# Rebalancing the attention setup phase: score-weight folding on GpSimd, all adjacency casts on VectorE, four projection banks, and a new order of setup work on ScalarE, GpSimd, VectorE and TensorE

A Trainium2 kernel in raw Bass, reviewed for correctness before it was run.

## The reference

~~~python
import numpy as np
import jax
import jax.numpy as jnp
def _softmax(x, axis=-1):
    return jax.nn.softmax(x, axis=axis)
def _gelu(x):
    return jax.nn.gelu(x, approximate=True)
def _silu(x):
    return jax.nn.silu(x)
def _sigmoid(x):
    return jax.nn.sigmoid(x)
def _layernorm(x, axis=-1, eps=1e-05):
    m = jnp.mean(x, axis=axis, keepdims=True)
    v = jnp.var(x, axis=axis, keepdims=True)
    return (x - m) / jnp.sqrt(v + eps)
def _scatter_add(tgt, idx, src, axis=0):
    return tgt.at[idx].add(src)
def _segment_sum(src, seg, n):
    return jax.ops.segment_sum(src, seg, n)
kernel_name = 'mk_adj_ffn_d1_adj_r2_437445'
def setup_inputs(seed: int=0):
    np.random.seed(seed)
    _w = jnp.asarray
    def _rec_inputs():
        import jax
        import jax.numpy as jnp
        _gk = jax.random.key(seed)
        x = -0.0002928 + 1 * jax.random.normal(jax.random.fold_in(_gk, 1), (2048, 512), jnp.float32)
        _a = jax.random.bernoulli(jax.random.fold_in(_gk, 2), 0.0078125, (2048, 2048))
        _af = _a.astype(jnp.float32)
        adj = _af
        return (x, adj)
    x, adj = _rec_inputs()
    def _L0_gnn_setup():
        import jax, jax.numpy as jnp
        import numpy as np
        N = 2048
        D_IN = 512
        H = 16
        DH = D_IN // H
        ALPHA = 0.2
        MASK_VAL = -65500.0
        key = jax.random.key(seed)
        ks = jax.random.split(key, 7)
        x = jax.random.normal(ks[0], (N, D_IN), dtype=jnp.float32)
        adj = jax.random.randint(ks[1], (N, N), 0, 2).astype(jnp.float32)
        s = 1.0 / np.sqrt(D_IN)
        W_seq = jax.random.normal(ks[2], (D_IN, D_IN), dtype=jnp.float32) * s
        a1 = jax.random.normal(ks[3], (DH,), dtype=jnp.float32) / np.sqrt(DH)
        a2 = jax.random.normal(ks[4], (DH,), dtype=jnp.float32) / np.sqrt(DH)
        W_out = jax.random.normal(ks[5], (D_IN, D_IN), dtype=jnp.float32) * s
        b_out = jax.random.normal(ks[6], (D_IN,), dtype=jnp.float32) * 0.01
        return {'x': x, 'adj': adj, 'W_seq': W_seq, 'a1': a1, 'a2': a2, 'W_out': W_out, 'b_out': b_out}
    _L0_gnn_all = _L0_gnn_setup()
    _L0_gnn_in = {k: v for k, v in _L0_gnn_all.items() if k in ('W_seq', 'a1', 'a2', 'W_out', 'b_out')}
    del _L0_gnn_all
    def _L0_ffn_setup():
        import jax, jax.numpy as jnp
        import numpy as np
        DIM = 512
        LATENT = 256
        INTER = 256
        SHARED = 2048
        E = 8
        TOPK = 2
        NGROUP = 2
        TOPKG = 1
        NORM_TOPK = True
        SCALE = 1.0
        B, S = (2, 512)
        def relu2(x):
            r = jnp.maximum(x, 0.0)
            return r * r
        key = jax.random.key(seed)
        ks = jax.random.split(key, 8)
        def w(k, shape, std=0.02):
            return jax.random.normal(k, shape, dtype=jnp.float32) * std
        return {'x': jax.random.normal(ks[0], (B, S, DIM), dtype=jnp.float32), 'gate': w(ks[1], (E, DIM)), 'corr_bias': jnp.zeros((E,), jnp.float32), 'w1': w(ks[2], (E, INTER, LATENT)), 'w2': w(ks[3], (E, LATENT, INTER)), 'fc1_w': w(ks[4], (LATENT, DIM)), 'fc2_w': w(ks[5], (DIM, LATENT)), 'up_w': w(ks[6], (SHARED, DIM)), 'down_w': w(ks[7], (DIM, SHARED))}
    _L0_ffn_all = _L0_ffn_setup()
    _L0_ffn_in = {k: v for k, v in _L0_ffn_all.items() if k in ('gate', 'corr_bias', 'w1', 'w2', 'fc1_w', 'fc2_w', 'up_w', 'down_w')}
    del _L0_ffn_all
    return {'x': x, 'adj': adj, 'L0_gnn_W_seq': _L0_gnn_in['W_seq'], 'L0_gnn_a1': _L0_gnn_in['a1'], 'L0_gnn_a2': _L0_gnn_in['a2'], 'L0_gnn_W_out': _L0_gnn_in['W_out'], 'L0_gnn_b_out': _L0_gnn_in['b_out'], 'L0_ffn_gate': _L0_ffn_in['gate'], 'L0_ffn_corr_bias': _L0_ffn_in['corr_bias'], 'L0_ffn_w1': _L0_ffn_in['w1'], 'L0_ffn_w2': _L0_ffn_in['w2'], 'L0_ffn_fc1_w': _L0_ffn_in['fc1_w'], 'L0_ffn_fc2_w': _L0_ffn_in['fc2_w'], 'L0_ffn_up_w': _L0_ffn_in['up_w'], 'L0_ffn_down_w': _L0_ffn_in['down_w']}
def reference(x, adj, L0_gnn_W_seq, L0_gnn_a1, L0_gnn_a2, L0_gnn_W_out, L0_gnn_b_out, L0_ffn_gate, L0_ffn_corr_bias, L0_ffn_w1, L0_ffn_w2, L0_ffn_fc1_w, L0_ffn_fc2_w, L0_ffn_up_w, L0_ffn_down_w):
    import jax
    import jax.numpy as jnp
    def _L0_gnn_ref(x, adj, W_seq, a1, a2, W_out, b_out):
        import jax, jax.numpy as jnp
        import numpy as np
        N = 2048
        D_IN = 512
        H = 16
        DH = D_IN // H
        ALPHA = 0.2
        MASK_VAL = -65500.0
        seq = (x @ W_seq).reshape(N, H, DH)
        score1 = jnp.einsum('nhd,d->hn', seq, a1)
        score2 = jnp.einsum('nhd,d->hn', seq, a2)
        scores = score1[:, :, None] + score2[:, None, :]
        scores = jax.nn.leaky_relu(scores, negative_slope=ALPHA)
        scores = scores + (1.0 - adj)[None, :, :] * MASK_VAL
        attn = jax.nn.softmax(scores, axis=-1)
        hidden = jnp.einsum('hij,jhd->ihd', attn, seq).reshape(N, D_IN)
        hidden = hidden @ W_out + b_out
        return jax.nn.elu(hidden)
    def _L0_ffn_ref(x, gate, corr_bias, w1, w2, fc1_w, fc2_w, up_w, down_w):
        import jax, jax.numpy as jnp
        import numpy as np
        DIM = 512
        LATENT = 256
        INTER = 256
        SHARED = 2048
        E = 8
        TOPK = 2
        NGROUP = 2
        TOPKG = 1
        NORM_TOPK = True
        SCALE = 1.0
        B, S = (2, 512)
        def relu2(x):
            r = jnp.maximum(x, 0.0)
            return r * r
        Bv, Sv, D = x.shape
        xf = x.reshape(-1, D)
        N = xf.shape[0]
        scores = jax.nn.sigmoid(xf.astype(jnp.float32) @ gate.T)
        sfc = scores + corr_bias
        gs = E // NGROUP
        if NGROUP > 1:
            group_scores = jax.lax.top_k(sfc.reshape(N, NGROUP, gs), 2)[0].sum(-1)
            gidx = jax.lax.top_k(group_scores, TOPKG)[1]
            gmask = jnp.zeros((N, NGROUP), sfc.dtype).at[jnp.arange(N)[:, None], gidx].set(1.0)
            smask = jnp.repeat(gmask, gs, axis=1)
            sfc = jnp.where(smask > 0, sfc, 0.0)
        sel = jax.lax.top_k(sfc, TOPK)[1]
        top_scores = jnp.take_along_axis(scores, sel, axis=1)
        if NORM_TOPK:
            top_scores = top_scores / (top_scores.sum(-1, keepdims=True) + 1e-20)
        flat = sel.reshape(-1)
        perm = jnp.argsort(flat, stable=True)
        sorted_eid = flat[perm]
        scores_sorted = top_scores.reshape(-1)[perm]
        tok = perm // TOPK
        lat = xf @ fc1_w.T
        xs = lat[tok]
        out = jnp.zeros_like(xs)
        for e in range(E):
            he = relu2(xs @ w1[e].T) @ w2[e].T
            out = jnp.where((sorted_eid == e)[:, None], he, out)
        out = out * scores_sorted[:, None]
        comb = jnp.zeros((N, LATENT), out.dtype).at[tok].add(out)
        routed = comb @ fc2_w.T * SCALE
        shared = relu2(xf @ up_w.T) @ down_w.T
        return (routed + shared).reshape(Bv, Sv, D)
    x = x + _L0_gnn_ref(_layernorm(x, axis=-1), adj, L0_gnn_W_seq, L0_gnn_a1, L0_gnn_a2, L0_gnn_W_out, L0_gnn_b_out)
    x = x + _L0_ffn_ref(_layernorm(x, axis=-1)[None], L0_ffn_gate, L0_ffn_corr_bias, L0_ffn_w1, L0_ffn_w2, L0_ffn_fc1_w, L0_ffn_fc2_w, L0_ffn_up_w, L0_ffn_down_w)[0]
    return x
_drawn_inputs = setup_inputs
def setup_inputs(seed=0):
    import zlib
    import numpy as np
    out = dict(_drawn_inputs(seed))
    spreads = {'L0_ffn_corr_bias': (0.0, 0.8)}
    factors = {'L0_gnn_b_out': 6.335,
     'L0_ffn_gate': 8.0,
     'L0_ffn_w1': 8.0,
     'L0_ffn_w2': 8.0,
     'L0_ffn_fc1_w': 8.0,
     'L0_ffn_fc2_w': 8.0,
     'L0_ffn_up_w': 8.0,
     'L0_ffn_down_w': 8.0}
    for name, (base, spread) in spreads.items():
        noise = np.random.default_rng([zlib.crc32(name.encode()), seed]).standard_normal(out[name].shape)
        drawn = base * np.exp(spread * noise) if base else spread * noise
        out[name] = jnp.asarray(drawn.astype(out[name].dtype))
    for name, factor in factors.items():
        out[name] = (out[name] * factor).astype(out[name].dtype)
    return out
~~~

## The kernel before

This version passed the check below.

Parts that the change does not touch are left out, as marked.

~~~python
from contextlib import ExitStack
import concourse.bass as bass
from concourse import mybir
f32 = mybir.dt.float32
f16 = mybir.dt.float16
f8 = mybir.dt.float8e4
f32r = mybir.dt.float32r
u8 = mybir.dt.uint8
u32 = mybir.dt.uint32
ALU = mybir.AluOpType
ACT = mybir.ActivationFunctionType
AX = mybir.AxisListType
P = 128
N = 2048
D = 512
H = 16
DH = D // H
T = N // P
KD = D // P
W1 = DH + 1
WD = 2 * W1
WV = 2 * WD
IC = 1024
IT = IC // P
NIC = N // IC
MB = 4
AB = 3
UNITS = H * NIC
DVE_J = 7
E, LAT, INTER, SH = 8, 256, 256, 2048
TC = 512
NC_ = N // TC
TT = TC // P
KL, KI, FS = LAT // P, INTER // P, SH // P
EPS = 1e-5
ALPHA = 0.2
STEEP = 2.0 ** 60
ONE8, NEG8 = 56, 184
VTOP = 2.0 ** 14
def build(nc, x, adjT, w_seq, a1, a2, w_out, b_out, gateT, corr, w1T, w2T, fc1T, fc2T, upT, downT,
          ident_in, lower_in, out):
    s1_dram = nc.dram_tensor("s1_rows", (H, N), f32, kind="Internal").ap()
    x1_dram = nc.dram_tensor("x1_rows", (N, D), f32, kind="Internal").ap()
    w_dram = nc.dram_tensor("expert_weight_rows", (E, N), f32, kind="Internal").ap()
    ctx = ExitStack()
    with ctx:
        def sem(name):
            return ctx.enter_context(nc.semaphore(name))
        bank = [ctx.enter_context(nc.psum_tensor(f"bank{i}", [P, 512], f32)) for i in range(8)]
# ... lines 50 to 52 left out
        WORDS = (nc.sbuf_usable_end - SB0) // 4
        O_ARENA = T * H * W1
        hid_t = place("hid", 0, [O_ARENA])
        arena = place("arena", O_ARENA, [WORDS - O_ARENA])
        def at(off, words, dt=f32):
            v = arena[:, off - O_ARENA:off - O_ARENA + words]
            return v if dt == f32 else v.bitcast(dt)
        O_ADJ, O_V, O_M, O_VS, O_VT, O_S1B, O_SUM = O_ARENA, 16640, 24832, 41216, 43328, 44384, 46432
        O_SMALL = O_SUM + 4 * IT * WD
        adj8 = at(O_ADJ, 8192, f8).rearrange("p (j i) -> p j i", j=T)
        adjw = at(O_ADJ, 8192, u32).rearrange("p (j i) -> p j i", j=T)
        x_sb = at(O_M, 8192).rearrange("p (t d) -> p t d", t=T)
        xnT = at(O_M + 8192, 8192).rearrange("p (k n) -> p k n", k=KD)
        m8 = at(O_M, 16384, f8).rearrange("p (b j i) -> p b j i", b=MB, j=T)
        mu8 = at(O_M, 16384, u8).rearrange("p (b j i) -> p b j i", b=MB, j=T)
        mw = at(O_M, 16384, u32).rearrange("p (b j i) -> p b j i", b=MB, j=T)
        adj_in = hid_t[:, 0:AB * N].rearrange("p (b i) -> p b i", b=AB)
        wseq_sb = hid_t[:, AB * N:AB * N + KD * D].rearrange("p (k n) -> p k n", k=KD)
        hid = hid_t.rearrange("p (t h c) -> p t h c", t=T, h=H)
        v_sb = at(O_V, T * D).rearrange("p (t d) -> p t d", t=T)
        vs = at(O_VS, 2112, f16).rearrange("p (b j c) -> p b j c", b=2, j=T)
        wa_tmp = at(O_VS, KD * D).rearrange("p (a c) -> p a c", c=DH)
        vtmp = at(O_VT, 1056).rearrange("p (j c) -> p j c", j=T)
        s1b = at(O_S1B, 2048).rearrange("p (b i) -> p b i", b=NIC)
        sums = at(O_SUM, 2 * IT * WD).rearrange("p (b t c) -> p b t c", b=2, t=IT)
        scaled = at(O_SUM + 2 * IT * WD, 2 * IT * WD).rearrange("p (b t c) -> p b t c", b=2, t=IT)
        s1T = at(O_SUM, N)[0:H, :]
        top = [O_SMALL]
        def small(words, dt=f32):
            top[0] += words
            assert top[0] <= WORDS
# ... lines 84 to 111 left out
        dve_step, act_step, pool_step = sem("dve_step"), sem("act_step"), sem("pool_step")
        wa_ready, var_ready, std_ready, xn_ready = sem("wa_ready"), sem("var_ready"), sem("std_ready"), sem("xn_ready")
        xt_in_psum, xt_copied, seq_in_psum, v_copied = sem("xt_in_psum"), sem("xt_copied"), sem("seq_in_psum"), sem("v_copied")
        s_in_psum = sem("s_in_psum")
        s_copied, s1t_in_psum, s1t_copied, s1_stored = sem("s_copied"), sem("s1t_in_psum"), sem("s1t_copied"), sem("s1_stored")
        tops_ready, topr_ready, expin_ready, exp_ready = sem("tops_ready"), sem("topr_ready"), sem("expin_ready"), sem("exp_ready")
        s1_staged = [sem("s1_staged_lo"), sem("s1_staged_hi")]
        bn_ready = sem("bn_ready")
        ones_ready, deg_in_psum = sem("ones_ready"), sem("deg_in_psum")
        adj_cast = [sem("adj_cast_dve"), sem("adj_cast_act")]
        SEQ_BANK = [bank[2], bank[3], bank[5]]
        DEG_BANK = [bank[0], bank[1], bank[6], bank[7]]
        def setup_loads(sp):
            for g in range(4):
                sp.dma_start(x_sb[:, 4 * g:4 * g + 4, :],
                             x[512 * g:512 * g + 512, :].rearrange("(t p) d -> p t d", p=P)
                             ).then_inc(x_loaded[g], 16)
            for g in range(4):
                sp.wait_ge(x_loaded[g], 16)
            for n in range(T):
                if n >= AB:
                    sp.wait_ge(adj_cast[(n - AB) % 2], (n - AB) // 2 + 1)
                sp.dma_start(adj_in[:, n % AB, :], adjT[n * P:(n + 1) * P, :]).then_inc(adj_loaded[n % AB], 16)
        def setup_act(act):
            act.dma_start(ident, ident_in[:, :]).then_inc(consts_loaded, 16)
            act.dma_start(a_sb[:, 0, :], a1[None, :].to_broadcast([P, DH])).then_inc(consts_loaded, 16)
            act.dma_start(a_sb[:, 1, :], a2[None, :].to_broadcast([P, DH])).then_inc(consts_loaded, 16)
            act.dma_start(wseq_sb, w_seq.rearrange("(k p) n -> p k n", p=P)).then_inc(wseq_loaded, 16)
            def copy_xt(g):
                for t in range(4 * g, 4 * g + 4):
                    act.wait_ge(xt_in_psum, t + 1)
                    nc.scalar.copy(xnT[:, :, t * P:(t + 1) * P],
                                   bank[t % 2][:, :].rearrange("p (k n) -> p k n", k=KD)).then_inc(xt_copied, 1)
            def copy_v(*tiles):
                for t in tiles:
                    act.wait_ge(seq_in_psum, t + 1)
                    nc.scalar.copy(v_sb[:, t, :], SEQ_BANK[t % 3][:, :]).then_inc(v_copied, 1)
            def cast_adjacency(*tiles):
                for t in tiles:
                    act.wait_ge(adj_loaded[t % AB], 16 * (t // AB + 1))
                    nc.scalar.activation(adj8[:, t, :], adj_in[:, t % AB, :], ACT.Copy, scale=-1.0,
                                         saturate=False).then_inc(adj_cast[1], 1)
            copy_xt(0)
            copy_v(0)
            cast_adjacency(1)
            copy_v(1, 2)
            copy_xt(1)
            copy_xt(2)
            cast_adjacency(3)
            copy_v(3)
            copy_xt(3)
            cast_adjacency(5)
            copy_v(4)
            for c in range(4):
                act.wait_ge(s1t_in_psum, c + 1)
                nc.scalar.copy(s1T[:, c * 512:(c + 1) * 512], bank[c % 2][0:H, :]).then_inc(s1t_copied, 1)
            act.wait_ge(s1t_copied, 4)
            act.dma_start(s1_dram[:, :], s1T).then_inc(s1_stored, 16)
            cast_adjacency(7)
            act.wait_ge(expin_ready, 1)
            nc.scalar.activation(coef.rearrange("p h t c -> p t h c")[:, :, :, 0], zval, ACT.Exp)
            nc.scalar.activation(coef.rearrange("p h t c -> p t h c")[:, :, :, 1], zneg, ACT.Exp)
            nc.scalar.activation(bval, nval, ACT.Exp).then_inc(act_step, 1)
            act.wait_ge(act_step, 1)
            nc.scalar.activation(nval, nval, ACT.Exp, scale=ALPHA).then_inc(exp_ready, 1)
            act.wait_ge(s1_stored, 16)
            for k in range(2):
                act.dma_start(s1b[:, k, :], s1_dram[0:1, k * IC:(k + 1) * IC].to_broadcast([P, IC])).then_inc(s1_staged[k], 16)
            copy_v(5)
            cast_adjacency(9)
            copy_v(6, 7)
            cast_adjacency(11)
            copy_v(8)
            cast_adjacency(13)
            copy_v(9)
            return copy_v, cast_adjacency
        def setup_pool(pool):
            nc.gpsimd.memset(ones16, 1.0).then_inc(ones_ready, 1)
            nc.gpsimd.memset(neg_half, -0.5).then_inc(pool_step, 1)
            pool.wait_ge(pool_step, 1)
            for g in range(4):
                pool.wait_ge(var_ready, g + 1)
                nc.gpsimd.tensor_tensor(rstd[:, 4 * g:4 * g + 4], std[:, 4 * g:4 * g + 4], neg_half,
                                        ALU.pow).then_inc(std_ready, 1)
            for n, cols in enumerate((slice(0, H), slice(H, H + 1))):
                pool.wait_ge(tops_ready, n + 1)
                nc.gpsimd.partition_all_reduce(topr[:, cols], tops[:, cols], P, bass.bass_isa.ReduceOp.max).then_inc(topr_ready, 1)
        def setup_dve(dve):
            steps = [0]
            def step(ins):
                steps[0] += 1
                ins.then_inc(dve_step, 1)
                dve.wait_ge(dve_step, steps[0])
            def layer_norm(g):
                dve.wait_ge(x_loaded[g], 16)
                tiles = range(4 * g, 4 * g + 4)
# ... lines 208 to 213 left out
                nc.vector.tensor_scalar(std[:, 4 * g:4 * g + 4], mv[:, 4 * g:4 * g + 4, 1], EPS, None,
                                        ALU.add).then_inc(var_ready, 1)
                dve.wait_ge(std_ready, g + 1)
                for t in tiles:
                    nc.vector.tensor_scalar(x_sb[:, t, :], x_sb[:, t, :], mv[:, t, 0:1], rstd[:, t:t + 1],
                                            ALU.subtract, ALU.mult).then_inc(xn_ready, 1)
            def cast_adjacency(*tiles):
                for t in tiles:
                    dve.wait_ge(adj_loaded[t % AB], 16 * (t // AB + 1))
                    nc.vector.tensor_scalar(adj8[:, t, :], adj_in[:, t % AB, :], -1.0, None, ALU.mult,
                                            saturate=False).then_inc(adj_cast[0], 1)
            def largest_v(*tiles):
                for t in tiles:
                    dve.wait_ge(v_copied, t + 1)
                    last = nc.vector.reduce_max(vmx[:, t:t + 1], v_sb[:, t, :], AX.X, apply_absolute_value=True)
                return last
            layer_norm(0)
            dve.wait_ge(wseq_loaded, 16)
            dve.wait_ge(consts_loaded, 48)
            for s in range(2):
                step(nc.vector.tensor_tensor(wa_tmp, wseq_sb.rearrange("p k (h d) -> p (k h) d", d=DH),
                                             a_sb[:, s:s + 1, :].to_broadcast([P, KD * H, DH]), ALU.mult))
                step(nc.vector.reduce_sum(wa[:, :, s * H:(s + 1) * H],
                                          wa_tmp.rearrange("p (k h) d -> p k h d", k=KD), AX.X))
            dve.sem_inc(wa_ready, 1)
            layer_norm(1)
            cast_adjacency(0)
            layer_norm(2)
            cast_adjacency(2)
            layer_norm(3)
            cast_adjacency(4)
            cast_adjacency(6)
            dve.wait_ge(s_in_psum, T)
            nc.vector.tensor_copy(s_nat, bank[4][:, :].rearrange("p (t s) -> p t s", t=T)).then_inc(s_copied, 1)
            dve.wait_ge(s_copied, 1)
            nc.vector.reduce_max(tops[:, 0:H], s_nat[:, :, H:].rearrange("p t h -> p h t"), AX.X).then_inc(tops_ready, 1)
            nc.vector.tensor_scalar(neg_s2, s_nat[:, :, H:].rearrange("p t h -> p h t"), -1.0, None, ALU.mult)
            nc.vector.tensor_scalar(step_bias, s_nat[:, :, H:].rearrange("p t h -> p h t"), STEEP, None, ALU.mult)
            dve.wait_ge(topr_ready, 1)
            topb = topr[:, None, 0:H].to_broadcast([P, T, H])
            step(nc.vector.tensor_tensor(zval, s_nat[:, :, 0:H], topb, ALU.add))
            step(nc.vector.tensor_scalar(zneg, zval, -(1 - ALPHA), 0.0, ALU.mult, ALU.min))
            step(nc.vector.tensor_scalar(zval, zval, 1 - ALPHA, 0.0, ALU.mult, ALU.min))
            nc.vector.tensor_tensor(nval, s_nat[:, :, H:], topb, ALU.subtract).then_inc(expin_ready, 1)
            cast_adjacency(8)
            largest_v(0, 1, 2, 3, 4)
            cast_adjacency(10)
            largest_v(5, 6)
            def scale_columns():
                step(largest_v(14, 15))
                nc.vector.reduce_max(tops[:, H:H + 1], vmx, AX.X).then_inc(tops_ready, 1)
                dve.wait_ge(topr_ready, 2)
                step(nc.vector.tensor_scalar(gfac[:, 0:1], topr[:, H:H + 1], 1.0, None, ALU.max))
                step(nc.vector.reciprocal(gfac[:, 1:2], gfac[:, 0:1]))
                step(nc.vector.tensor_scalar(gfac[:, 2:3], gfac[:, 1:2], VTOP, None, ALU.mult))
                step(nc.vector.tensor_scalar(gfac[:, 3:4], gfac[:, 1:2], -VTOP, None, ALU.mult))
                dve.wait_ge(exp_ready, 1)
                step(nc.vector.tensor_scalar(bval, bval, gfac[:, 2:3], None, ALU.mult))
                nc.vector.tensor_scalar(nval, nval, gfac[:, 3:4], None, ALU.mult).then_inc(bn_ready, 1)
            def apply_empty_rows(chunks):
                for c in chunks:
# ... lines 275 to 281 left out
        def setup_pe(pe):
            def transpose(g):
                for t in range(4 * g, 4 * g + 4):
                    pe.wait_ge(xn_ready, t + 1)
                    if t >= 2:
                        pe.wait_ge(xt_copied, t - 1)
                    for k in range(KD):
                        last = nc.tensor.transpose(bank[t % 2][:, k * P:(k + 1) * P], x_sb[:, t, k * P:(k + 1) * P], ident)
                    last.then_inc(xt_in_psum, 1)
            def project(*tiles):
                for t in tiles:
                    pe.wait_ge(xt_copied, t + 1)
                    if t >= 3:
                        pe.wait_ge(v_copied, t - 2)
                    for k in range(KD):
                        last = nc.tensor.matmul(SEQ_BANK[t % 3][:, :], xnT[:, k, t * P:(t + 1) * P], wseq_sb[:, k, :],
                                                start=(k == 0), stop=(k == KD - 1))
                    last.then_inc(seq_in_psum, 1)
            def scores(g):
                for t in range(4 * g, 4 * g + 4):
                    pe.wait_ge(xt_copied, t + 1)
                    for k in range(KD):
                        last = nc.tensor.matmul(bank[4][:, t * 2 * H:(t + 1) * 2 * H], xnT[:, k, t * P:(t + 1) * P],
                                                wa[:, k, :], start=(k == 0), stop=(k == KD - 1))
                    last.then_inc(s_in_psum, 1)
            def degrees(*chunks):
                for c in chunks:
                    for j in range(T):
                        last = nc.tensor.matmul(DEG_BANK[c][:, :], ones16, adj8[:, j, c * 512:(c + 1) * 512],
                                                start=(j == 0), stop=(j == T - 1))
                    last.then_inc(deg_in_psum, 1)
            pe.wait_ge(consts_loaded, 48)
            transpose(0)
            pe.wait_ge(wseq_loaded, 16)
            project(0, 1, 2)
            transpose(1)
            pe.wait_ge(wa_ready, 1)
            scores(0)
            scores(1)
            transpose(2)
            scores(2)
            project(3)
            transpose(3)
            scores(3)
            project(4)
            pe.wait_ge(s_copied, 1)
            for c in range(4):
                if c >= 2:
                    pe.wait_ge(s1t_copied, c - 1)
                for q in range(4):
                    last = nc.tensor.transpose(bank[c % 2][0:H, q * P:(q + 1) * P], s_nat[:, 4 * c + q, 0:H], ident)
                last.then_inc(s1t_in_psum, 1)
            project(5, 6, 7, 8, 9, 10, 11, 12, 13)
            pe.wait_ge(s1t_copied, 4)
            pe.wait_ge(ones_ready, 1)
            for parity in range(2):
                pe.wait_ge(adj_cast[parity], T // 2)
            degrees(0, 1)
            project(14, 15)
            degrees(2, 3)
        x1 = hid_t.rearrange("p (t c) -> p t c", t=T)[:, :, 0:D]
        up_sb = place("up_sb", 8448, [KD, SH])
        down_sb = place("down_sb", 16640, [FS, D])
        xhl = [place("xt_high", 41216, [KD, N], f32r), place("xt_low", 33024, [KD, N], f32r)]
        wo_sb = place("wo_sb", 24832, [KD, D])
        xr = place("xr", 26880, [2, D])
        ident2 = place("ident2", 27904, [P])
        bout_sb = place("bout_sb", 28032, [D])
        corr_sb = place("corr_sb", 28544, [E])
# ... lines 351 to 379 left out
        GT = 4
        LAGX, LAGG = 1, 4
# ... lines 382 to 391 left out
        PAIRS = H // 2
# ... lines 393 to 397 left out
        GROUPS = [(0, 3), (3, 3), (6, 2)]
        GROUP_OF = [(g, i - GROUPS[g][0]) for i in range(IT) for g in [min(i // 3, 2)]]
        with nc.Block() as block:
            @block.sync
            def _(sp):
# ... lines 403 to 418 left out
                sp.dma_start(ident2, ident_in[:, :]).then_inc(c2_loaded, 16)
                sp.dma_start(bout_sb[0:1, :], b_out[None, :]).then_inc(c2_loaded, 16)
                sp.dma_start(corr_sb, corr[None, :].to_broadcast([P, E])).then_inc(c2_loaded, 16)
                sp.dma_start(lower_sb.rearrange("p e f -> p (e f)"), lower_in[None, :].to_broadcast([P, E * E])).then_inc(c2_loaded, 16)
                sp.dma_start(gate_sb, gateT.rearrange("(k p) e -> p k e", p=P)).then_inc(c2_loaded, 16)
                for t in range(2):
                    sp.dma_start(xr[:, t, :], x[t * P:(t + 1) * P, :]).then_inc(xr_loaded[t], 16)
            @block.scalar
            def _(act):
                copy_v, cast_adjacency = setup_act(act)
                def compare(p, k):
                    b = k // 2
                    if k % 2 == 0:
                        nc.scalar.copy(bias_now[:, b, :], step_bias[:, 2 * p + b, :]).then_inc(bias_copied, 1)
                        act.wait_ge(bias_copied, 2 * p + b + 1)
                    act.wait_ge(s1_staged[k % 2], 32 * p + 16 * (k // 2 + 1))
                    act.sem_inc(act_passed, 1)
                    for j in range(DVE_J, T):
                        last = nc.scalar.activation(m8[:, k, j, :], s1b[:, k % 2, :], ACT.Sigmoid,
                                                    bias=bias_now[:, b, j:j + 1], scale=STEEP, saturate=False)
                    last.then_inc(act_compared, 1)
                def split_high(p, b):
                    act.wait_ge(prod_ready, 2 * p + b + 1)
                    nc.scalar.copy(vs[:, b, :, 0:WD], vtmp).then_inc(hi_copied, 1)
                def body(p, last):
                    for k in range(4):
                        act.wait_ge(unit_in_psum, 4 * p + k + 1)
                        if not last:
                            if k % 2:
                                split_high(p + 1, k // 2)
                            compare(p + 1, k)
                compare(0, 0)
                cast_adjacency(15)
                copy_v(10, 11, 12, 13)
                compare(0, 1)
                copy_v(14, 15)
                split_high(0, 0)
                compare(0, 2)
                split_high(0, 1)
                compare(0, 3)
                with act.Fori(0, PAIRS - 1) as p:
                    body(p, False)
            @block.vector
            def _(dve):
                cast_adjacency, largest_v, scale_columns, apply_empty_rows = setup_dve(dve)
                def compare(p, k):
                    dve.wait_ge(s1_staged[k % 2], 32 * p + 16 * (k // 2 + 1))
                    for j in range(DVE_J):
# ... lines 467 to 487 left out
                def body(p, last):
                    for k in range(4):
                        dve.wait_ge(unit_in_psum, 4 * p + k + 1)
                        collect(p, k)
                        if not last:
                            compare(p + 1, k)
                            mask_own(p + 1, k)
                        if k == 0:
                            mask_acts(p, 3)
                        elif not last:
                            mask_acts(p + 1, k - 1)
                dve.sem_inc(sums_ready, 2)
                dve.wait_ge(xt_in_psum, T)
                cast_adjacency(12)
                compare(0, 0)
                cast_adjacency(14)
                largest_v(7, 8, 9)
                compare(0, 1)
                largest_v(10, 11, 12, 13)
                apply_empty_rows((0, 1))
                mask_own(0, 0)
                mask_acts(0, 0)
                scale_columns()
                apply_empty_rows((2, 3))
                mask_own(0, 1)
                mask_acts(0, 1)
                compare(0, 2)
                mask_own(0, 2)
                compare(0, 3)
# ... lines 517 to 521 left out
            @block.gpsimd
            def _(pool):
                setup_pool(pool)
                def build(p, b):
                    h = 2 * p + b
                    pool.wait_ge(vtmp_free, 2 * p + b + 1)
                    vh = v_sb.rearrange("p t (h d) -> p t h d", h=H)[:, :, h, :]
                    for c, val in enumerate((bval, nval)):
# ... lines 530 to 532 left out
                    last.then_inc(prod_ready, 1)
                    pool.wait_ge(prod_ready, 2 * p + b + 1)
                    pool.wait_ge(hi_copied, 2 * p + b + 1)
                    nc.gpsimd.tensor_tensor(vs[:, b, :, WD:], vtmp, vs[:, b, :, 0:WD], ALU.subtract).then_inc(lo_ready, 1)
                    pool.wait_ge(lo_ready, 2 * p + b + 1)
                    pool.sem_inc(vtmp_free, 1)
                def combine(p, k):
                    h = 2 * p + k // 2
                    tiles = slice((k % 2) * IT, (k % 2 + 1) * IT)
                    pool.wait_ge(sums_ready, 4 * p + k + 3)
                    for c in range(2):
                        last = nc.gpsimd.tensor_tensor(
                            scaled[:, k % 2, :, c * W1:(c + 1) * W1], sums[:, k % 2, :, c * W1:(c + 1) * W1],
                            coef[:, h, tiles, c:c + 1].to_broadcast([P, IT, W1]), ALU.mult)
                    last.then_inc(scaled_step, 1)
                    pool.wait_ge(scaled_step, 4 * p + k + 1)
                    nc.gpsimd.tensor_tensor(hid[:, tiles, h, :], scaled[:, k % 2, :, 0:W1],
                                            scaled[:, k % 2, :, W1:], ALU.add).then_inc(sums_free, 1)
                def body(p, last):
                    for k in range(4):
                        if k % 2 and not last:
                            pool.wait_ge(unit_in_psum, 4 * p + k + 1)
                            build(p + 1, k // 2)
                        combine(p, k)
                pool.sem_inc(sums_free, 2)
                pool.sem_inc(vtmp_free, 1)
                pool.wait_ge(bn_ready, 1)
                build(0, 0)
                build(0, 1)
# ... lines 562 to 588 left out
        with nc.Block() as block:
# ... lines 590 to 604 left out
            def _(act):
                act.dma_start(up_sb, upT.rearrange("(k p) f -> p k f", p=P)).then_inc(up_loaded, 16)
                act.dma_start(down_sb, downT.rearrange("(f p) n -> p f n", p=P)).then_inc(down_loaded, 16)
                def copy_h(t):
# ... lines 609 to 611 left out
                    nc.scalar.copy(hT[:, t % 2, :, :],
                                   bank[t % 2][:, :].rearrange("p (k n) -> p k n", k=KD)).then_inc(ht_copied, 1)
                def elu_parts(t):
                    act.wait_ge(y_in_psum, t + 1)
                    if t >= 2:
                        act.wait_ge(x1_ready, t - 1)
                    nc.scalar.activation(neg[:, t % 2, :], bank[2 + t % 2][:, :], ACT.Relu, scale=-1.0).then_inc(neg_step, 1)
                    nc.scalar.activation(pos[:, t % 2, :], bank[2 + t % 2][:, :], ACT.Relu).then_inc(pos_ready, 1)
                    act.wait_ge(neg_step, t + 1)
                    nc.scalar.activation(neg[:, t % 2, :], neg[:, t % 2, :], ACT.Exp, scale=-1.0).then_inc(e_ready, 1)
                def high_of_xt(t):
                    act.wait_ge(xt2_in_psum, t + 1)
                    nc.scalar.copy(xhl[0][:, :, t * P:(t + 1) * P],
                                   bank[4 + t % 2][:, :].rearrange("p (k n) -> p k n", k=KD)).then_inc(xth_copied, 1)
                def exp_gate(g):
                    act.wait_ge(gate_in_psum, GT * (g + 1))
                    nc.scalar.activation(enx[:, GT * g:GT * g + GT, :],
                                         bank[6 + g % 2][:, 0:GT * E].rearrange("p (t e) -> p t e", t=GT),
                                         ACT.Exp, scale=-1.0).then_inc(enx_ready, 1)
                def copy_w(g):
                    act.wait_ge(wt_in_psum, g + 1)
                    if g:
                        act.wait_ge(w_stored, 16 * g)
                    nc.scalar.copy(wT, bank[0][0:E, :]).then_inc(wt_copied, 1)
                copy_h(0)
                for t in range(T + LAGG + 1):
# ... lines 638 to 647 left out
            @block.gpsimd
            def _(pool):
                nc.gpsimd.memset(ones_row, 1.0).then_inc(ones2_ready, 1)
                nc.gpsimd.memset(minus_half, -0.5).then_inc(half_ready, 1)
                pool.wait_ge(half_ready, 1)
                pool.wait_ge(rden_ready, 1)
                def normalise(t):
                    if t >= 2:
                        pool.wait_ge(ht_in_psum, t - 1)
                    nc.gpsimd.tensor_tensor(hn[:, t % 2, :].rearrange("p (h d) -> p h d", h=H), hid[:, t, :, 0:DH],
                                            rden[:, t, :].rearrange("p (h o) -> p h o", o=1).to_broadcast([P, H, DH]),
                                            ALU.mult).then_inc(hn_ready, 1)
                def root(t):
                    pool.wait_ge(var2_ready, t + 1)
                    nc.gpsimd.tensor_tensor(rstd2[:, t:t + 1], std2[:, t:t + 1], minus_half, ALU.pow).then_inc(std2_ready, 1)
                for t in range(T + 3):
                    if t < T:
# ... lines 665 to 668 left out
            def _(dve):
                steps = [0]
                def step(ins):
                    steps[0] += 1
                    ins.then_inc(d2, 1)
                    dve.wait_ge(d2, steps[0])
                nc.vector.reciprocal(rden, hid[:, :, :, DH]).then_inc(rden_ready, 1)
                dve.wait_ge(c2_loaded, 80)
                step(nc.vector.tensor_copy(gate_hl[:, 0, :, :], gate_sb))
                nc.vector.tensor_tensor(gate_hl[:, 1, :, :], gate_sb, gate_hl[:, 0, :, :].bitcast(f32),
                                        ALU.subtract).then_inc(gate_ready, 1)
                def residual(t):
# ... lines 681 to 685 left out
                    dve.wait_ge(e_ready, t + 1)
                    nc.vector.tensor_tensor(x1[:, t, :], x1[:, t, :], neg[:, t % 2, :], ALU.add).then_inc(x1_ready, 1)
                    dve.wait_ge(x1_ready, t + 1)
                    step(nc.vector.bn_stats(stat62[:, t % 2, :], x1[:, t, :]))
                    step(nc.vector.bn_aggr(mv2[:, t, :], stat62[:, t % 2, :]))
                def norm(t):
                    if t >= 2:
                        dve.wait_ge(xt2_in_psum, t - 1)
                    nc.vector.tensor_scalar(xn2[:, t % 2, :], x1[:, t, :], mv2[:, t, 0:1], rstd2[:, t:t + 1],
                                            ALU.subtract, ALU.mult).then_inc(xn2_ready, 1)
                def low_of_xt(t):
                    dve.wait_ge(xth_copied, t + 1)
# ... lines 698 to 700 left out
                def route(g):
# ... lines 702 to 727 left out
                    tt(w_all[:, GT * g:GT * g + GT, :], chosen,
                       wsum[:, 1, :].rearrange("p (t o) -> p t o", o=1).to_broadcast([P, GT, E]), ALU.mult).then_inc(w_ready, 1)
                    dve.wait_ge(w_ready, g + 1)
                for t in range(T + LAGG + 2):
                    if t < T:
                        residual(t)
                    if t < T:
                        nc.vector.tensor_scalar(std2[:, t:t + 1], mv2[:, t, 1:2], EPS, None, ALU.add).then_inc(var2_ready, 1)
                    if 0 <= t - LAGX < T:
                        dve.wait_ge(std2_ready, t - LAGX + 1)
# ... lines 738 to 743 left out
            def _(pe):
                def transpose_h(t):
# ... lines 746 to 750 left out
                    last.then_inc(ht_in_psum, 1)
                def project(t):
                    pe.wait_ge(ht_copied, t + 1)
                    if t >= 2:
# ... lines 755 to 797 left out
        GEN = KL + FS + E * KI
        EXP0 = KL + FS
        NS = GEN - KL
        EB = 4
# ... lines 802 to 847 left out
        with nc.Block() as block:
# ... lines 849 to 873 left out
            def _(act):
# ... lines 875 to 877 left out
                def high_a(c, n):
                    expert_loaded(act, c, n)
                    src = a_source(n)
                    nc.scalar.copy(sa[:, n % 2, 0, 0:src.shape[1], :], src).then_inc(a_high, 1)
                high_a(0, 0)
                high_a(0, 1)
                with act.Fori(0, NC_) as c:
                    for n in range(GEN):
                        act.wait_ge(up_in_psum, GEN * c + n + 1)
                        if n < KL:
                            nc.scalar.copy(lhl[:, 0, n, :], up_bank(n)[:, :]).then_inc(relu_ready, 1)
                        else:
                            act.wait_ge(h_ready, NS * c + n - KL + 1)
                            nc.scalar.activation(relu_sb[:, n % 2, :], up_bank(n)[:, :], ACT.Relu).then_inc(relu_ready, 1)
                        high_a(c, (n + 2) % GEN)
                        if n >= KL:
                            m = n - KL
                            act.wait_ge(down_done, NS * c + m + 1)
                            src = b_source(n)
                            nc.scalar.copy(sb_[:, n % 2, 0, 0:src.shape[1]], src).then_inc(b_high, 1)
                            act.wait_ge(sq_ready, NS * c + m + 1)
                            nc.scalar.copy(hhl[:, n % 2, 0, :], relu_sb[:, n % 2, :]).then_inc(h_high, 1)
                    act.wait_ge(down_done, NS * c + NS + 2)
                    for l in range(KL):
                        nc.scalar.copy(comb_sb[:, l, :], cb[l][:, :]).then_inc(comb_ready, 1)
            @block.vector
            def _(dve):
# ... lines 905 to 917 left out
                with dve.Fori(0, NC_) as c:
                    for n in range(GEN):
# ... lines 920 to 925 left out
                        elif n < EXP0:
                            nc.vector.tensor_tensor(r, r, r, ALU.mult).then_inc(sq_ready, 1)
                        else:
                            e, q = divmod(n - EXP0, KI)
                            if q == 0:
                                dve.wait_ge(wrow_loaded[e % 2], 16 * (E // 2) * c + 16 * (e // 2 + 1))
                            nc.vector.tensor_tensor(rw, r, wrow[:, e % 2, :], ALU.mult).then_inc(w_scaled, 1)
                            dve.wait_ge(w_scaled, E * KI * c + n - EXP0 + 1)
                            nc.vector.tensor_tensor(r, r, rw, ALU.mult).then_inc(sq_ready, 1)
                        low_a((n + 2) % GEN, GEN * c + n + 3)
                        if n >= KL:
# ... lines 937 to 947 left out
                        if n == EXP0:
                            dve.wait_ge(down_done, NS * c + FS + 2)
                            for t in range(TT):
                                dve.wait_ge(x1_loaded[t], 16 * c + 16)
                                nc.vector.tensor_tensor(acc[:, t, :], ob[t][:, :], acc[:, t, :], ALU.add).then_inc(acc_done, 1)
                    for t in range(TT):
                        dve.wait_ge(y2_in_psum, TT * c + t + 1)
                        dve.wait_ge(acc_done, 2 * TT * c + 2 * TT + t + 1)
                        nc.vector.tensor_tensor(acc[:, t, :], ob[t][:, :], acc[:, t, :], ALU.add).then_inc(acc_done, 1)
            @block.gpsimd
            def _(pool):
                for t in range(TT):
                    pool.sem_inc(stored[t], 16)
                with pool.Fori(0, NC_) as c:
                    for n in range(EXP0 - 2, GEN):
                        if n + 2 < GEN:
                            pool.wait_ge(a_high, GEN * c + n + 3)
                            src = a_source(n + 2)
                            nc.gpsimd.tensor_tensor(sa[:, n % 2, 1, 0:KL, :], src, sa[:, n % 2, 0, 0:KL, :].bitcast(f32),
                                                    ALU.subtract).then_inc(ea_ready, 1)
                        if n >= EXP0:
                            pool.wait_ge(b_high, NS * c + n - KL + 1)
                            nc.gpsimd.tensor_tensor(sb_[:, n % 2, 1, 0:LAT], b_source(n), sb_[:, n % 2, 0, 0:LAT].bitcast(f32),
                                                    ALU.subtract).then_inc(eb_ready, 1)
            @block.tensor
            def _(pe):
                TERMS = ((0, 0), (0, 1), (1, 0))
# ... lines 975 to 1032 left out
_INS = ["x", "adjT", "w_seq", "a1", "a2", "w_out", "b_out", "gateT", "corr", "w1T", "w2T", "fc1T", "fc2T", "upT",
        "downT", "ident", "lower"]
def kernel(**inputs):
# ... lines 1036 to 1060 left out
    for name in _INS:
        a = np.ascontiguousarray(data[name])
        arrays[f"in_{name}"] = a
        args.append(nc.dram_tensor(f"in_{name}", a.shape, mybir.dt.from_np(a.dtype), kind="ExternalInput").ap())
    args.append(nc.dram_tensor("out_0", (N, D), f32, kind="ExternalOutput").ap())
# ... lines 1066 to 1069 left out
~~~

## The change

The setup phase shifts work between engines so that VectorE reaches the layer norms sooner and ScalarE is left with PSUM evacuation and the score staging. GpSimd now folds `a1` and `a2` into `w_seq` with two broadcast products and a halving tree, in a `wa_tmp` enlarged to hold both products. VectorE casts all sixteen adjacency tiles in order, counted by a single `adj_cast`. The value projection rotates over four PSUM banks instead of three, so TensorE can run further ahead of ScalarE's copies, and the call order on ScalarE, GpSimd, VectorE and TensorE is rewoven to match.

~~~diff
--- before.py
+++ after.py
@@ -70,9 +70,9 @@
         wseq_sb = hid_t[:, AB * N:AB * N + KD * D].rearrange("p (k n) -> p k n", k=KD)
         hid = hid_t.rearrange("p (t h c) -> p t h c", t=T, h=H)
         v_sb = at(O_V, T * D).rearrange("p (t d) -> p t d", t=T)
         vs = at(O_VS, 2112, f16).rearrange("p (b j c) -> p b j c", b=2, j=T)
-        wa_tmp = at(O_VS, KD * D).rearrange("p (a c) -> p a c", c=DH)
+        wa_tmp = at(O_VS, 2 * KD * D).rearrange("p (s k h d) -> p s k h d", s=2, k=KD, h=H)
         vtmp = at(O_VT, 1056).rearrange("p (j c) -> p j c", j=T)
         s1b = at(O_S1B, 2048).rearrange("p (b i) -> p b i", b=NIC)
         sums = at(O_SUM, 2 * IT * WD).rearrange("p (b t c) -> p b t c", b=2, t=IT)
         scaled = at(O_SUM + 2 * IT * WD, 2 * IT * WD).rearrange("p (b t c) -> p b t c", b=2, t=IT)
@@ -117,11 +117,11 @@
         tops_ready, topr_ready, expin_ready, exp_ready = sem("tops_ready"), sem("topr_ready"), sem("expin_ready"), sem("exp_ready")
         s1_staged = [sem("s1_staged_lo"), sem("s1_staged_hi")]
         bn_ready = sem("bn_ready")
         ones_ready, deg_in_psum = sem("ones_ready"), sem("deg_in_psum")
-        adj_cast = [sem("adj_cast_dve"), sem("adj_cast_act")]
-        SEQ_BANK = [bank[2], bank[3], bank[5]]
-        DEG_BANK = [bank[0], bank[1], bank[6], bank[7]]
+        adj_cast, wa_step = sem("adj_cast"), sem("wa_step")
+        SEQ_BANK = [bank[2], bank[3], bank[5], bank[6]]
+        DEG_BANK = [bank[0], bank[1], bank[7], bank[6]]
         def setup_loads(sp):
             for g in range(4):
                 sp.dma_start(x_sb[:, 4 * g:4 * g + 4, :],
                              x[512 * g:512 * g + 512, :].rearrange("(t p) d -> p t d", p=P)
@@ -129,9 +129,9 @@
             for g in range(4):
                 sp.wait_ge(x_loaded[g], 16)
             for n in range(T):
                 if n >= AB:
-                    sp.wait_ge(adj_cast[(n - AB) % 2], (n - AB) // 2 + 1)
+                    sp.wait_ge(adj_cast, n - AB + 1)
                 sp.dma_start(adj_in[:, n % AB, :], adjT[n * P:(n + 1) * P, :]).then_inc(adj_loaded[n % AB], 16)
         def setup_act(act):
             act.dma_start(ident, ident_in[:, :]).then_inc(consts_loaded, 16)
             act.dma_start(a_sb[:, 0, :], a1[None, :].to_broadcast([P, DH])).then_inc(consts_loaded, 16)
@@ -144,31 +144,17 @@
                                    bank[t % 2][:, :].rearrange("p (k n) -> p k n", k=KD)).then_inc(xt_copied, 1)
             def copy_v(*tiles):
                 for t in tiles:
                     act.wait_ge(seq_in_psum, t + 1)
-                    nc.scalar.copy(v_sb[:, t, :], SEQ_BANK[t % 3][:, :]).then_inc(v_copied, 1)
-            def cast_adjacency(*tiles):
-                for t in tiles:
-                    act.wait_ge(adj_loaded[t % AB], 16 * (t // AB + 1))
-                    nc.scalar.activation(adj8[:, t, :], adj_in[:, t % AB, :], ACT.Copy, scale=-1.0,
-                                         saturate=False).then_inc(adj_cast[1], 1)
-            copy_xt(0)
-            copy_v(0)
-            cast_adjacency(1)
-            copy_v(1, 2)
-            copy_xt(1)
-            copy_xt(2)
-            cast_adjacency(3)
-            copy_v(3)
-            copy_xt(3)
-            cast_adjacency(5)
-            copy_v(4)
+                    nc.scalar.copy(v_sb[:, t, :], SEQ_BANK[t % 4][:, :]).then_inc(v_copied, 1)
+            for g in range(4):
+                copy_xt(g)
+                copy_v(g)
             for c in range(4):
                 act.wait_ge(s1t_in_psum, c + 1)
                 nc.scalar.copy(s1T[:, c * 512:(c + 1) * 512], bank[c % 2][0:H, :]).then_inc(s1t_copied, 1)
             act.wait_ge(s1t_copied, 4)
             act.dma_start(s1_dram[:, :], s1T).then_inc(s1_stored, 16)
-            cast_adjacency(7)
             act.wait_ge(expin_ready, 1)
             nc.scalar.activation(coef.rearrange("p h t c -> p t h c")[:, :, :, 0], zval, ACT.Exp)
             nc.scalar.activation(coef.rearrange("p h t c -> p t h c")[:, :, :, 1], zneg, ACT.Exp)
             nc.scalar.activation(bval, nval, ACT.Exp).then_inc(act_step, 1)
@@ -176,24 +162,40 @@
             nc.scalar.activation(nval, nval, ACT.Exp, scale=ALPHA).then_inc(exp_ready, 1)
             act.wait_ge(s1_stored, 16)
             for k in range(2):
                 act.dma_start(s1b[:, k, :], s1_dram[0:1, k * IC:(k + 1) * IC].to_broadcast([P, IC])).then_inc(s1_staged[k], 16)
-            copy_v(5)
-            cast_adjacency(9)
-            copy_v(6, 7)
-            cast_adjacency(11)
-            copy_v(8)
-            cast_adjacency(13)
-            copy_v(9)
-            return copy_v, cast_adjacency
+            return copy_v
         def setup_pool(pool):
             nc.gpsimd.memset(ones16, 1.0).then_inc(ones_ready, 1)
             nc.gpsimd.memset(neg_half, -0.5).then_inc(pool_step, 1)
             pool.wait_ge(pool_step, 1)
-            for g in range(4):
+            def root(g):
                 pool.wait_ge(var_ready, g + 1)
                 nc.gpsimd.tensor_tensor(rstd[:, 4 * g:4 * g + 4], std[:, 4 * g:4 * g + 4], neg_half,
                                         ALU.pow).then_inc(std_ready, 1)
+            root(0)
+            root(1)
+            pool.wait_ge(wseq_loaded, 16)
+            pool.wait_ge(consts_loaded, 48)
+            for k in range(2):
+                last = nc.gpsimd.tensor_tensor(wa_tmp[:, k].rearrange("p k h d -> p (k h) d"), wseq_sb.rearrange("p k (h d) -> p (k h) d", d=DH),
+                                        a_sb[:, k:k + 1, :].to_broadcast([P, KD * H, DH]), ALU.mult)
+            last.then_inc(wa_step, 1)
+            root(2)
+            half = DH // 2
+            steps = 1
+            rows = wa_tmp.rearrange("p s k h d -> p (s k h) d")
+            while half > 1:
+                pool.wait_ge(wa_step, steps)
+                nc.gpsimd.tensor_tensor(rows[:, :, 0:half], rows[:, :, 0:half], rows[:, :, half:2 * half],
+                                        ALU.add).then_inc(wa_step, 1)
+                steps += 1
+                half //= 2
+            pool.wait_ge(wa_step, steps)
+            for k in range(2):
+                last = nc.gpsimd.tensor_tensor(wa[:, :, k * H:(k + 1) * H], wa_tmp[:, k, :, :, 0], wa_tmp[:, k, :, :, 1], ALU.add)
+            last.then_inc(wa_ready, 1)
+            root(3)
             for n, cols in enumerate((slice(0, H), slice(H, H + 1))):
                 pool.wait_ge(tops_ready, n + 1)
                 nc.gpsimd.partition_all_reduce(topr[:, cols], tops[:, cols], P, bass.bass_isa.ReduceOp.max).then_inc(topr_ready, 1)
         def setup_dve(dve):
@@ -220,32 +222,23 @@
             def cast_adjacency(*tiles):
                 for t in tiles:
                     dve.wait_ge(adj_loaded[t % AB], 16 * (t // AB + 1))
                     nc.vector.tensor_scalar(adj8[:, t, :], adj_in[:, t % AB, :], -1.0, None, ALU.mult,
-                                            saturate=False).then_inc(adj_cast[0], 1)
+                                            saturate=False).then_inc(adj_cast, 1)
             def largest_v(*tiles):
                 for t in tiles:
                     dve.wait_ge(v_copied, t + 1)
                     last = nc.vector.reduce_max(vmx[:, t:t + 1], v_sb[:, t, :], AX.X, apply_absolute_value=True)
                 return last
             layer_norm(0)
-            dve.wait_ge(wseq_loaded, 16)
-            dve.wait_ge(consts_loaded, 48)
-            for s in range(2):
-                step(nc.vector.tensor_tensor(wa_tmp, wseq_sb.rearrange("p k (h d) -> p (k h) d", d=DH),
-                                             a_sb[:, s:s + 1, :].to_broadcast([P, KD * H, DH]), ALU.mult))
-                step(nc.vector.reduce_sum(wa[:, :, s * H:(s + 1) * H],
-                                          wa_tmp.rearrange("p (k h) d -> p k h d", k=KD), AX.X))
-            dve.sem_inc(wa_ready, 1)
             layer_norm(1)
+            layer_norm(2)
             cast_adjacency(0)
-            layer_norm(2)
-            cast_adjacency(2)
             layer_norm(3)
-            cast_adjacency(4)
-            cast_adjacency(6)
+            cast_adjacency(1, 2, 3)
             dve.wait_ge(s_in_psum, T)
             nc.vector.tensor_copy(s_nat, bank[4][:, :].rearrange("p (t s) -> p t s", t=T)).then_inc(s_copied, 1)
+            cast_adjacency(4)
             dve.wait_ge(s_copied, 1)
             nc.vector.reduce_max(tops[:, 0:H], s_nat[:, :, H:].rearrange("p t h -> p h t"), AX.X).then_inc(tops_ready, 1)
             nc.vector.tensor_scalar(neg_s2, s_nat[:, :, H:].rearrange("p t h -> p h t"), -1.0, None, ALU.mult)
             nc.vector.tensor_scalar(step_bias, s_nat[:, :, H:].rearrange("p t h -> p h t"), STEEP, None, ALU.mult)
@@ -254,12 +247,11 @@
             step(nc.vector.tensor_tensor(zval, s_nat[:, :, 0:H], topb, ALU.add))
             step(nc.vector.tensor_scalar(zneg, zval, -(1 - ALPHA), 0.0, ALU.mult, ALU.min))
             step(nc.vector.tensor_scalar(zval, zval, 1 - ALPHA, 0.0, ALU.mult, ALU.min))
             nc.vector.tensor_tensor(nval, s_nat[:, :, H:], topb, ALU.subtract).then_inc(expin_ready, 1)
-            cast_adjacency(8)
-            largest_v(0, 1, 2, 3, 4)
-            cast_adjacency(10)
-            largest_v(5, 6)
+            cast_adjacency(5, 6)
+            largest_v(0, 1, 2, 3)
+            cast_adjacency(7)
             def scale_columns():
                 step(largest_v(14, 15))
                 nc.vector.reduce_max(tops[:, H:H + 1], vmx, AX.X).then_inc(tops_ready, 1)
                 dve.wait_ge(topr_ready, 2)
@@ -290,12 +282,12 @@
                     last.then_inc(xt_in_psum, 1)
             def project(*tiles):
                 for t in tiles:
                     pe.wait_ge(xt_copied, t + 1)
-                    if t >= 3:
-                        pe.wait_ge(v_copied, t - 2)
+                    if t >= 4:
+                        pe.wait_ge(v_copied, t - 3)
                     for k in range(KD):
-                        last = nc.tensor.matmul(SEQ_BANK[t % 3][:, :], xnT[:, k, t * P:(t + 1) * P], wseq_sb[:, k, :],
+                        last = nc.tensor.matmul(SEQ_BANK[t % 4][:, :], xnT[:, k, t * P:(t + 1) * P], wseq_sb[:, k, :],
                                                 start=(k == 0), stop=(k == KD - 1))
                     last.then_inc(seq_in_psum, 1)
             def scores(g):
                 for t in range(4 * g, 4 * g + 4):
@@ -312,34 +304,36 @@
                     last.then_inc(deg_in_psum, 1)
             pe.wait_ge(consts_loaded, 48)
             transpose(0)
             pe.wait_ge(wseq_loaded, 16)
-            project(0, 1, 2)
+            project(0)
             transpose(1)
+            project(1)
+            transpose(2)
             pe.wait_ge(wa_ready, 1)
             scores(0)
             scores(1)
-            transpose(2)
+            project(2)
+            transpose(3)
             scores(2)
+            scores(3)
             project(3)
-            transpose(3)
-            scores(3)
-            project(4)
             pe.wait_ge(s_copied, 1)
             for c in range(4):
                 if c >= 2:
                     pe.wait_ge(s1t_copied, c - 1)
                 for q in range(4):
                     last = nc.tensor.transpose(bank[c % 2][0:H, q * P:(q + 1) * P], s_nat[:, 4 * c + q, 0:H], ident)
                 last.then_inc(s1t_in_psum, 1)
-            project(5, 6, 7, 8, 9, 10, 11, 12, 13)
+            project(4, 5, 6, 7, 8, 9, 10, 11, 12, 13)
             pe.wait_ge(s1t_copied, 4)
             pe.wait_ge(ones_ready, 1)
-            for parity in range(2):
-                pe.wait_ge(adj_cast[parity], T // 2)
+            pe.wait_ge(adj_cast, T)
             degrees(0, 1)
             project(14, 15)
-            degrees(2, 3)
+            degrees(2)
+            pe.wait_ge(v_copied, T)
+            degrees(3)
         x1 = hid_t.rearrange("p (t c) -> p t c", t=T)[:, :, 0:D]
         up_sb = place("up_sb", 8448, [KD, SH])
         down_sb = place("down_sb", 16640, [FS, D])
         xhl = [place("xt_high", 41216, [KD, N], f32r), place("xt_low", 33024, [KD, N], f32r)]
@@ -424,9 +418,9 @@
                 for t in range(2):
                     sp.dma_start(xr[:, t, :], x[t * P:(t + 1) * P, :]).then_inc(xr_loaded[t], 16)
             @block.scalar
             def _(act):
-                copy_v, cast_adjacency = setup_act(act)
+                copy_v = setup_act(act)
                 def compare(p, k):
                     b = k // 2
                     if k % 2 == 0:
                         nc.scalar.copy(bias_now[:, b, :], step_bias[:, 2 * p + b, :]).then_inc(bias_copied, 1)
@@ -446,12 +440,13 @@
                         if not last:
                             if k % 2:
                                 split_high(p + 1, k // 2)
                             compare(p + 1, k)
+                copy_v(4, 5)
                 compare(0, 0)
-                cast_adjacency(15)
+                copy_v(6, 7, 8, 9)
+                compare(0, 1)
                 copy_v(10, 11, 12, 13)
-                compare(0, 1)
                 copy_v(14, 15)
                 split_high(0, 0)
                 compare(0, 2)
                 split_high(0, 1)
@@ -497,14 +492,22 @@
                         elif not last:
                             mask_acts(p + 1, k - 1)
                 dve.sem_inc(sums_ready, 2)
                 dve.wait_ge(xt_in_psum, T)
+                cast_adjacency(8)
+                compare(0, 0)
+                cast_adjacency(9, 10)
+                largest_v(4, 5)
+                cast_adjacency(11)
+                largest_v(6, 7)
                 cast_adjacency(12)
-                compare(0, 0)
+                compare(0, 1)
+                cast_adjacency(13)
+                largest_v(8, 9)
                 cast_adjacency(14)
-                largest_v(7, 8, 9)
-                compare(0, 1)
-                largest_v(10, 11, 12, 13)
+                largest_v(10, 11)
+                cast_adjacency(15)
+                largest_v(12, 13)
                 apply_empty_rows((0, 1))
                 mask_own(0, 0)
                 mask_acts(0, 0)
                 scale_columns()
~~~

## The check

The check is the build for the chip, then a run in the instruction-level simulator with its race detector on. The run must end, and the outputs must be finite and agree with the reference within bounds. The ways it can end:

A. it passes
B. a data race: two accesses to the same memory (SBUF, PSUM or DRAM) that nothing orders, a PSUM bank conflict among them
C. a semaphore race: a wait that different increments can meet, or an increment or clear that is not ordered with a wait and can change what the wait sees
D. deadlock or hang: instructions wait on each other for ever, whether the build finds the cycle, the simulator stops, or the run times out
E. NaN or inf turns up in an output or on the way
F. wrong values: finite, but they differ from the reference by more than the check allows
G. a read of memory that was never written or still holds another tile's data, or an access out of bounds
H. the build refuses the kernel: no space, an operand or instruction that the hardware rules do not allow, or a check of the builder such as low-precision accumulation
I. the chip stops the program with an error

## The review, before the run

**Enlarged `wa_tmp` (riskiest overlap).** It now spans words 41216 to 45312. That covers `vs` (to 43328), `vtmp` (to 44384) and the first 928 words of `s1b`.
- The first `s1b` write is the ScalarE-issued DMA after `act.wait_ge(s1_stored, 16)`. The chain behind it is: final pool add, `wa_ready`, PE `scores`, `s_in_psum`, `s_copied`, `s1t_in_psum`, `s1t_copied`, `s1_stored`. Every link is a wait, so the DMA is ordered after the pool reads.
- `vtmp` is written by pool itself after `bn_ready`. `vs` is written by ScalarE after `prod_ready`, which pool increments later.
- `s1T` starts at 46432, outside the region.

**Tree on pool.** The two products share one increment on the second, which is sound on an in-order queue; `combine` already uses the same idiom.
- `half` takes 16, 8, 4, 2, giving four increments. `wa_step` ends at 5 and the last wait is for `steps` = 5.
- The final add of elements 0 and 1 completes the sum of 32.
- Output columns `k*H:(k+1)*H` keep a1 first and a2 second.
- Inputs are guarded by `wseq_loaded` 16 and `consts_loaded` 48. All of `wa_tmp` is written before it is read.
- Each add is elementwise within a partition, so no Q7 core reads another core's partitions.

**Pool against VectorE.** `root(2)` needs `var_ready` 3, which depends only on `x_loaded[2]` and earlier norms. `root(3)` comes after the tree, and the tree waits only on `wa_step`. VectorE's `layer_norm(3)` waits for it without a cycle.

**`adj_cast`.** VectorE is now the only incrementer, in order 0; 1,2,3; 4; 5,6; 7; 8; 9,10; 11; 12; 13; 14; 15. The wait `n - AB + 1` therefore means that tile n−3, the last user of that `adj_in` slot, is done. PE waits for 16, and there are 16 casts.

**PE and ScalarE interleave.**
- `copy_v(g)` precedes `copy_xt(g+1)`. `transpose(1)` needs `xt_copied` up to 6, so ScalarE must pass `copy_v(0)`; `project(0)` is already issued.
- `project(1)` precedes `transpose(2)`, and `project(2)` precedes `transpose(3)`.
- `scores(3)` needs 16 copies, none of which depends on `project(3)`.

**Late part.**
- `project(13)` needs `v_copied` 10, which ScalarE reaches after `compare(0, 0)`.
- `cast_adjacency(15)` sits behind `largest_v(10, 11)`, which needs `v_copied` 12. Projections 10 and 11 precede PE's `adj_cast` wait, so there is no cycle.
- SP leaves `setup_loads` after cast 12, which needs only `v_copied` 8. The later `s1b` reloads can then start.
- `degrees(3)` waits for 16 value copies. ScalarE issues `copy_v(14, 15)` before `split_high(0, 0)`.

**PSUM.**
- With four banks, `project(t)` waits `v_copied` t−3, so tile t−4 has left the bank.
- Bank 6 holds tiles 3, 7, 11 and 15, then degree chunk 3, guarded by `pe.wait_ge(v_copied, T)`.
- Chunk 2 moves to bank 7, which nothing else in setup uses.
- Banks 0 and 1 pass from transposes to `s1T` after `xt_copied` 16, and to degrees after `s1t_copied` 4.
- Chunks 2 and 3 still use banks 6 and 7, only swapped.

**Reuse of `x_sb` and `xnT` as masks.** ScalarE passed `xt_in_psum` 16 before `compare(0, 0)`, and `seq_in_psum` 16 before `compare(0, 2)`. VectorE waits `xt_in_psum` T first, and passes `v_copied` 16 before its `compare(0, 2)`.

**Numerics.** VectorE casts may store −0.0 in more tiles. Even tiles already came from VectorE on both sides of `DVE_J`, so every mask path has met that value. The score sums change only in rounding.

**Least trust.** The enlarged `wa_tmp` deserves the least trust: an alias in the undisplayed allocations would be overwritten. The `small` allocator starts at `O_SMALL`, above the region. The partial index `wa_tmp[:, k]` is a minor build risk.

Chances: A 0.87, B 0.04, C 0.01, D 0.03, E 0.005, F 0.02, G 0.005, H 0.015, I 0.005.

Forecast: A

## The result

The version passed the check.

## Which parts matter

Each of these was run through the same check:

- the change without its part at lines 231 to 297 (from `dve.wait_ge(wseq_loaded, 16)`) of the kernel before: was refused by the build ("AssertionError: tensor_tensor free size mismatch: AP[0] has 4096 elements per partition, AP[1] has 2048 elements per partition /   line 1079, in kernel: build(nc, *args) /   line 466, in build: @block.vector")

## Why

The pass covers the build, the simulator with its race detector, and the values. The reasons below are read from the code, because the one partial run stopped at a shape check in the build.

**Enlarged `wa_tmp`.** It spans words 41216 to 45312: all of `vs`, all of `vtmp`, and the first 928 words of `s1b`.
- The earliest `s1b` write is ScalarE's DMA behind `act.wait_ge(s1_stored, 16)`. That store needs `s1t_copied` 4, which needs TensorE's transposes, `s_copied`, all sixteen `scores`, and `wa_ready`. Pool raises `wa_ready` on its last `wa` add, so its reads of `wa_tmp` come first.
- `vtmp` is written later by pool itself, and `vs` by ScalarE after `prod_ready` and then by pool after `hi_copied`.
- Issuing the `s1b` DMA without that chain would have let it overwrite part of the second product (not run).

**The tree.** Each halving add waits for `wa_step` at `steps`. The products give one increment and halves 16, 8, 4 and 2 give four, so the final wait is for 5. The last add joins elements 0 and 1 of each 32-wide head. Starting `steps` one higher would have left the first wait unmet for ever (not run).

**The partial run.** Restoring lines 231 to 297, which hold the old VectorE block, VectorE's old order of casts and the old three-bank `project`, was refused at the VectorE product: "AP[0] has 4096 elements per partition, AP[1] has 2048 elements per partition". The old code writes `wa_tmp` whole, one product at a time, and the new buffer holds two products. So the old VectorE block, as written, cannot stand beside the new shape. The run stopped at the build and says nothing about semaphores, banks or order.

**Bank 6.** `SEQ_BANK[t % 4]` puts tiles 3, 7, 11 and 15 there, and degree chunk 3 follows.
- Among projections, `pe.wait_ge(v_copied, t - 3)` ensures tile t−4 has been copied out.
- For the degree chunk, `project(15)` itself has waited only for 12 copies. `pe.wait_ge(v_copied, T)` before `degrees(3)` is what holds TensorE until tile 15 has left. Without it, TensorE could write the bank while ScalarE reads it (not run).
- Swapping `DEG_BANK` lets `degrees(2)` run in bank 7 ahead of that wait.

**One `adj_cast`.** VectorE alone increments it, in tile order 0 to 15, so a count of `n - AB + 1` means tile n−3 has been cast and its slot is free. Casts split over two engines on one semaphore would have broken that meaning (not run).

**No cycle in the late part.** TensorE waits for `adj_cast` 16 after `project(13)`. VectorE reaches cast 15 after `largest_v(10, 11)`, which needs twelve value copies. ScalarE can make those, since projections 0 to 13 stand before TensorE's wait. Had VectorE placed `largest_v(14, 15)` before cast 15, the loop would have closed: project 14 follows the `adj_cast` wait and `degrees(0, 1)` (not run).

**Masks over `x_sb` and `xnT`.** Mask buffers 0 and 1 lie on `x_sb`, 2 and 3 on `xnT`. ScalarE has seen `xt_in_psum` 16 before its `compare(0, 0)` and `seq_in_psum` 16 before its `compare(0, 2)`. VectorE waits for `xt_in_psum` T, and for sixteen value copies inside `scale_columns`, before the matching compares.

**Not settled.** No run removes a single wait, so which waits are necessary is reasoning. The later `s1b` reloads, the body of `apply_empty_rows` and part of the allocations are among the lines left out. No timing is shown, so whether the rebalancing is faster is open.

## On a chip

The pass leaves open how the GpSimd tree behaves beside VectorE's casts and norms: the Trainium skill's SBUF page says the two engines share a port pair as an exclusive lock, so one can block the other for a whole instruction. Whether the change gains time on a chip rests on nothing shown.

## The review in hindsight

The forecast was right. The deciding step was to lay `wa_tmp` out in words, "covers `vs` (to 43328), `vtmp` (to 44384) and the first 928 words of `s1b`", and then to close the new overlap with the chain from `wa_ready` to `s1_stored` link by link. The second was to place TensorE's `adj_cast` wait against VectorE's later `largest_v` calls and show that projections 10 and 11 stand before it.

The doubt over `wa_tmp[:, k]` was settled by the build accepting it. Two statements rest on less than the rest: that the later `s1b` reloads "can then start" depends on lines left out, and bank 7 being free holds for the visible setup code. Neither turned out wrong.

The review did not remark that the new `wa_tmp` shape makes the old VectorE block unbuildable, which the partial run shows. That was not needed for the verdict.

## What to carry to other kernels

When a scratch buffer grows inside a hand-placed arena, compute its new end in words, list every buffer it now covers, and follow the waits from the scratch's last reader to each neighbour's first writer, and from any earlier use of a neighbour to the scratch's first writer. When a buffer's shape changes, move every user in the same change: here the old user beside the new shape was refused for 4096 elements against 2048. When work moves between engines, recount each semaphore's increments and place every blocking wait in code order against the work that must satisfy it.
